# A change to a kernel

A Trainium2 kernel in raw Bass. Each change is traced through the code before it is run; then its result is given, and at the end why.

## The inputs

From the reference program:

~~~python
kernel_name = 'mk_xattn_ffn_d2_seqx_r8_37a8e2'
~~~

The reference program's inputs, by name, type and shape:

~~~text
x: float32 [16, 56, 256]
ctx_1024: float32 [16, 1500, 128]
L0_xattn_Wq: float32 [256, 256]
L0_xattn_bq: float32 [256]
L0_xattn_Wk: float32 [128, 256]
L0_xattn_bk: float32 [256]
L0_xattn_Wv: float32 [128, 256]
L0_xattn_bv: float32 [256]
L0_xattn_Wkv_dca: float32 [128, 512]
L0_xattn_bkv_dca: float32 [512]
L0_xattn_qn_w: float32 [16]
L0_xattn_qn_b: float32 [16]
L0_xattn_kn_w: float32 [16]
L0_xattn_kn_b: float32 [16]
L0_xattn_kn_dca_w: float32 [16]
L0_xattn_kn_dca_b: float32 [16]
L0_xattn_Wo: float32 [256, 256]
L0_xattn_bo: float32 [256]
L0_ffn_input_ids: int32 [4, 128]
L0_ffn_gate_w: float32 [16, 256]
L0_ffn_gate_b: float32 [16]
L0_ffn_W1: float32 [16, 176, 256]
L0_ffn_W3: float32 [16, 176, 256]
L0_ffn_W2: float32 [16, 256, 176]
L0_ffn_Ws1: float32 [176, 256]
L0_ffn_Ws3: float32 [176, 256]
L0_ffn_Ws2: float32 [256, 176]
L1_xattn_Wq: float32 [256, 2048]
L1_xattn_Wk: float32 [128, 2048]
L1_xattn_Wv: float32 [128, 2048]
L1_xattn_Wo: float32 [2048, 256]
L1_xattn_gq: float32 [128]
L1_xattn_gk: float32 [128]
L1_ffn_w_gate: float32 [832, 256]
L1_ffn_w_up: float32 [832, 256]
L1_ffn_w_down: float32 [256, 832]
~~~

## The kernel

This version passes the check below. Parts that the changes do not touch are left out, as marked.

~~~python
from contextlib import ExitStack
import numpy as np
import concourse.bass as bass
from concourse import mybir
F32 = mybir.dt.float32
BF16 = mybir.dt.bfloat16
F32R = mybir.dt.float32r
U32 = mybir.dt.uint32
ALU = mybir.AluOpType
ACT = mybir.ActivationFunctionType
X = mybir.AxisListType.X
P = 128
B, NQ, D = 16, 56, 256
C, H = 128, 16
HQ = H * NQ
HALF = HQ // 2
SEQ, DCA = 1500, 16
NK = 12
TT = 2 * NQ
NT = B // 2
T = B * NQ
HD0, HD1 = D // H, 128
# ... lines 23 to 25 left out
LASTF = FI - 6 * P
KR1 = SEQ - (NK - 1) * P
KR0 = KR1 - DCA
# ... lines 29 to 35 stand in the diff
def first_splits(nc, g, ctx):
    sb = lambda n, s, d=F32: ctx.enter_context(nc.sbuf_tensor(f"n_{n}", s, d))
    N = lambda n: g.sem(f"n_{n}")
    WN = H * HD1
# ... lines 40 to 44 left out
    g.yh, g.yl = [[sb(f"{n}{i}", [P, SEQ], F32R) for i in range(2)] for n in ("yh", "yl")]
# ... lines 46 to 63 left out
def split_first_weights(dve, g):
    by_head = lambda t: t.rearrange("p (h d) -> p h d", h=H)
# ... lines 66 to 80 left out
def phase_keys(nc, g):
    with ExitStack() as ctx:
        sb = lambda n, s, d=F32: ctx.enter_context(nc.sbuf_tensor(f"n_{n}", s, d))
        N = lambda n: g.sem(f"n_{n}")
        two = lambda n: [N(f"{n}{i}") for i in range(2)]
        KB, KH, TLAG = 6, 4, 6
        wh, wl, kvh, kvl, kbias = g.wh, g.wl, g.kvh, g.kvl, g.kbias
        yT, yh, yl = g.yT, g.yh, g.yl
        yT_in, y_high, y_split, w_split = g.yT_in, g.y_high, g.y_split, g.w_split
        sq = sb("sq", [P, 3, 1024])
# ... lines 91 to 94 left out
        slot = [ctx.enter_context(nc.psum_tensor(f"n_slot{i}", [P, 1024], F32)) for i in range(3)]
        kv = ctx.enter_context(nc.psum_tensor("n_kv", [P, 2 * D], F32))
        tp = ctx.enter_context(nc.psum_tensor("n_tp", [P, 2, P], F32))
        set_up = N("set_up")
        prod, slot_free, sq_free = N("prod"), N("slot_free"), N("sq_free")
        scaled, rooted, inverted = N("scaled"), N("rooted"), N("inverted")
        kv_psum, k_copied, k_biased, v_copied, squared, summed = [
            N(n) for n in ("kv_psum", "k_copied", "k_biased", "v_copied", "squared", "summed")]
        root0, inv0, k_hat, kT_psum, kT_copied = [N(n) for n in ("root0", "inv0", "k_hat", "kT_psum", "kT_copied")]
        y_stored, v_stored, k_stored = two("y_stored"), two("v_stored"), two("k_stored")
        block = ctx.enter_context(nc.Block())
        by_head = lambda t: t.rearrange("p (h d) -> p h d", h=H)
# ... lines 107 to 272 left out
        def _(dve):
# ... lines 274 to 277 left out
            def scale(b):
# ... lines 279 to 283 left out
            def step(b, i, pair):
                for j in range(NK):
                    def sums(s):
                        n, unit = rows1(j), 2 * (NK * b + j) + s
                        dve.wait_ge(slot_free, unit + 1)
                        dve.tensor_reduce(g.rk[0:n, b, j, 8 * s:8 * s + 8],
                                          sq[0:n, (2 * j + s) % 3, :].rearrange("p (h d) -> p h d", h=8), X, ALU.add)\
                            .then_inc(sq_free, 1)
# ... lines 292 to 296 left out
                    if held(c):
                        n, t = rows0(k), NK * c + k
                        dve.wait_ge(squared, t + 1)
                        dve.tensor_reduce(rs[0:n, k, :], by_head(ksq[0:n, k % 2, :]), X, ALU.add).then_inc(summed, 1)
                    c, _, k = behind(b, i, j, 3)
                    if held(c) and j % 2 == 1:
                        dve.wait_ge(root0, NK * c + k + 2)
                        dve.reciprocal(rs[:, k:k + 2, :], rs[:, k:k + 2, :]).then_inc(inv0, 2)
                    if held(b):
                        sums(1)
                    if held(b - 1):
                        if j == 1:
                            scale(b - 1)
                        if j == 9:
                            invert(b - 1, 0)
                            invert(b - 1, 3)
                        if j == 10:
# ... lines 314 to 320 stand in the diff
        ps = [ctx.enter_context(nc.psum_tensor(f"{name}_ps{i}", [P, 512], F32)) for i in range(4)]
# ... lines 322 to 327 stand in the diff
                dve.bn_stats(st[:, t, :], g.x[:, t, :]).then_inc(stats, 1)
            dve.wait_ge(stats, NT)
            for t in range(NT):
# ... lines 331 to 334 left out
            dve.reciprocal(rs[:, :], rs[:, :]).then_inc(std, 1)
            dve.wait_ge(std, 3)
            for t in range(NT):
                dve.tensor_scalar(g.xn[:, t, :], g.x[:, t, :], mv[:, t, 0:1], rs[:, t:t + 1],
                                  ALU.subtract, ALU.mult).then_inc(xn_ready, 1)
            for n in range(0, 4, 2):
                dve.wait_ge(tr, n + 1)
                dve.tensor_copy(g.xnT[:, n // 2, 0:HALF], ps[n][:, 0:HALF]).then_inc(copied, 1)
        @block.scalar
        def _(act):
            act.wait_ge(std, 1)
            act.activation(rs[:, :], rs[:, :], ACT.Sqrt).then_inc(std, 1)
            for n in range(1, 4, 2):
                act.wait_ge(tr, n + 1)
                act.activation(g.xnT[:, n // 2, HALF:T], ps[n][:, 0:HALF], ACT.Copy).then_inc(copied, 1)
        @block.tensor
        def _(pe):
            for n in range(4):
                k, half = n // 2, n % 2
                pe.wait_ge(xn_ready, 4 * half + 4)
                for t in range(4):
                    mm = pe.transpose(ps[n][:, t * TT:(t + 1) * TT],
                                      g.xn[:, 4 * half + t, k * P:(k + 1) * P], g.ident[0:TT, 0:TT])
                mm.then_inc(tr, 1)
def phase_queries0(nc, g):
    with ExitStack() as ctx:
        sb = lambda n, s, d=F32: ctx.enter_context(nc.sbuf_tensor(f"q0_{n}", s, d))
        S = lambda n: g.sem(f"q0_{n}")
        dif, wqa = sb("dif", [P, P]), sb("wqa", [P, 2, D])
        eps = sb("eps", [P, 1])
        qa, qc, sq, rq, qw = [[sb(f"{n}{i}", [P, T]) for i in range(2)] for n in ("qa", "qc", "sq", "rq", "qw")]
        q4 = sb("q4", [P, 4, T], F32R)
        ps = [ctx.enter_context(nc.psum_tensor(f"q0_ps{i}", [P, 2, 512], F32)) for i in range(4)]
        in_done = S("in_done")
        q_psum, q_ready, c_psum, c_ready, sq_ready = S("q_psum"), S("q_ready"), S("c_psum"), S("c_ready"), S("sq_ready")
        sum_psum, rooted, inverted = S("sum_psum"), S("rooted"), S("inverted")
        qn_ready, qs_ready = S("qn_ready"), S("qs_ready")
        eps_set, qw_ready, d_psum, high, split, stored = [
            S(n) for n in ("eps_set", "qw_ready", "d_psum", "high", "split", "stored")]
        block = ctx.enter_context(nc.Block())
        v2 = lambda t: t[:, :].rearrange("p (a n) -> p a n", a=2)
        v2n = lambda half, n: q4[:, 2 * half + n, :].rearrange("p (a n) -> p a n", a=2)
        @block.sync
        def _(sp):
            sp.dma_start(wqa[:, :, :], g.a["L0_Wq"]).then_inc(in_done, 16)
            sp.dma_start(g.cols[:, :, :], g.a["cols0"]).then_inc(in_done, 16)
            sp.dma_start(dif[:, :], g.a["dif"]).then_inc(in_done, 16)
            load_splits(sp, g)
            for half in range(2):
                sp.wait_ge(split, half + 1)
                for n in range(2 * half, 2 * half + 2):
                    sp.dma_start(g.qcdram[:, :, n, :].rearrange("b p q -> p b q"),
                                 q4[:, n, :].bitcast(F32).rearrange("p (b q) -> p b q", b=B)).then_inc(stored, 16)
            sp.wait_ge(stored, 64)
# ... lines 389 to 411 left out
        def _(pool):
            split_context(pool, g)
# ... lines 414 to 456 left out
def phase_dca(nc, g):
    NKD = B * DCA
    GB = 4
    with ExitStack() as ctx:
        sb = lambda n, s, d=F32: ctx.enter_context(nc.sbuf_tensor(f"d_{n}", s, d))
        S = lambda n: g.sem(f"d_{n}")
# ... lines 463 to 469 left out
        eps = sb("eps", [P, 1])
# ... lines 471 to 473 left out
        sc = [ctx.enter_context(nc.psum_tensor(f"d_sc{i}", [P, 1024], F32)) for i in range(2)]
        pt, pv = [ctx.enter_context(nc.psum_tensor(f"d_{n}", [P, 512], F32)) for n in ("pt", "pv")]
        po = [ctx.enter_context(nc.psum_tensor(f"d_po{i}", [P, 512], F32)) for i in range(2)]
        y_in, w_in, eps_set, rep_ready = S("y_in"), S("w_in"), S("eps_set"), S("rep_ready")
        k_psum, k_steps, v_var, rooted, kT_psum, kT_ready, km_ready = [
            S(n) for n in ("k_psum", "k_steps", "v_var", "rooted", "kT_psum", "kT_ready", "km_ready")]
# ... lines 480 to 482 left out
        block = ctx.enter_context(nc.Block())
# ... lines 484 to 486 left out
        def _(sp):
            sp.dma_start(ydT[:, :], g.a["ydT"]).then_inc(y_in, 16)
            sp.dma_start(wkd[:, :], g.a["L0_Wkd"]).then_inc(w_in, 16)
            sp.dma_start(wvd[:, :], g.a["L0_Wvd"]).then_inc(w_in, 16)
            load_first_keys(sp, g)
# ... lines 492 to 572 left out
        def _(pool):
            pool.memset(eps[:, :], 1e-6).then_inc(eps_set, 1)
            pool.wait_ge(y_in, 16)
            pool.tensor_copy(yrep[:, :, :, :], ydT[:, :].rearrange("p (b k) -> p b k", b=B).unsqueeze(2)
                             .broadcast_to([P, B, 8, DCA])).then_inc(rep_ready, 1)
        @block.vector
        def _(dve):
# ... lines 580 to 614 left out
            def shift(n):
                s3 = sc[n % 2][0:NQ, :].rearrange("p (m k) -> p m k", k=DCA)
                dve.wait_ge(s_psum, n + 1)
                dve.tensor_reduce(smax[n % 2][:, :], s3, X, ALU.max).then_inc(s_max, 1)
# ... lines 619 to 621 left out
                dve.tensor_tensor(p3(n), s3, along(smax[n % 2][:, :]), ALU.subtract).then_inc(s_ready, 1)
            shift(0)
            shift(1)
            for n in range(G):
                dve.wait_ge(p_ready, n + 1)
                dve.tensor_reduce(den[n % 2][:, :], p3(n), X, ALU.add).then_inc(p_sum, 1)
                dve.wait_ge(p_sum, n + 1)
                dve.reciprocal(den[n % 2][:, :], den[n % 2][:, :]).then_inc(p_inv, 1)
                dve.wait_ge(p_inv, n + 1)
                dve.tensor_tensor(p3(n), p3(n), along(den[n % 2][:, :]), ALU.mult).then_inc(pn_ready, 1)
                masked_values(2 * n + 1)
                if n + 1 < G:
# ... lines 634 to 795 stand in the diff
def load_rows(sp, g, b, i):
    sp.dma_start(g.y1[i][:, 0:NK - 1, 0:C],
                 g.a["ctx"][b, 0:(NK - 1) * P, :].rearrange("(j p) c -> p j c", p=P)).then_inc(g.y1_in[i], 16)
    sp.dma_start(g.y1[i][0:KR1, NK - 1, 0:C],
                 g.a["ctx"][b, (NK - 1) * P:SEQ, :]).then_inc(g.y1_in[i], 16)
def load_split(sp, g, b, i):
    sp.dma_start(g.yh[i][:, :].bitcast(F32), g.yhdram[b]).then_inc(g.ys_in[i], 16)
    sp.dma_start(g.yl[i][:, :].bitcast(F32), g.yldram[b]).then_inc(g.ys_in[i], 16)
# ... lines 804 to 807 left out
def phase_attention1(nc, g):
    rows = lambda j: P if j < NK - 1 else KR1
    LAG = 5
# ... lines 811 to 817 left out
    qd, od = g.qdram, g.odram
    with ExitStack() as ctx:
# ... lines 820 to 826 stand in the diff
        rden, on, oT = sb("rden", [P, FT]), sb("on", [P, FT, C]), sb("oT", [P, HQ])
        ring = [ctx.enter_context(nc.psum_tensor(f"a1_ring{i}", [P, 512], F32)) for i in range(RING)]
        tb = ctx.enter_context(nc.psum_tensor(f"a1_tb", [P, 512], F32))
        ob = [ctx.enter_context(nc.psum_tensor(f"a1_ob{i}", [P, 512], F32)) for i in range(3)]
        N = lambda n: g.sem(f"a1_{n}")
        q_in = N("q_in")
        one_set, q_high, q_split = N("one_set"), N("q_high"), N("q_split")
# ... lines 834 to 838 left out
        oT_ready, oT_copied, stored = N("oT_ready"), N("oT_copied"), N("stored")
        dve_shifted = N("dve_shifted")
        m_psum, m_copied = N("m_psum"), N("m_copied")
        block = ctx.enter_context(nc.Block())
        from_ = lambda b, least: not isinstance(b, int) or b >= least
        def steps(step):
            step(0, 0, 0, True, True, False, False)
            step(1, 0, 1, True, True, True, False)
            yield
            step(B - 2, B // 2 - 1, 0, True, True, True, True)
            step(B - 1, B // 2 - 1, 1, True, False, True, True)
            step(B, B // 2, 0, False, False, True, True)
            step(B + 1, B // 2, 1, False, False, False, True)
        @block.sync
        def _(sp):
            def load_queries(b, i):
                sp.dma_start(Q[:, :], qd[b]).then_inc(q_in, 16)
# ... lines 856 to 859 left out
                load_queries(b, i)
                load_split(sp, g, b, i)
# ... lines 862 to 868 stand in the diff
            with sp.Fori(0, B // 2 - 2) as u:
                for i in range(2):
# ... lines 871 to 877 left out
            sp.wait_ge(stored, 16 * (B // 2))
            sp.dma_start(g.ot0, od[0:B // 2].rearrange("b c n -> c b n")).then_inc(g.ot0_in, 16)
            sp.wait_ge(stored, 16 * B)
        @block.tensor
        def _(pe):
            def step(b, pair, i, front, nxt, back, end):
                def scores(j):
# ... lines 885 to 888 left out
                    for half in range(2):
# ... lines 890 to 899 left out
                        cols = slice(half * HALF, (half + 1) * HALF)
                        dst = ring[r][0:n, 0:HALF]
                        high, low = yh[i][:, j * P:j * P + n], yl[i][:, j * P:j * P + n]
# ... lines 903 to 945 left out
                def weights(lo, hi):
# ... lines 947 to 957 left out
                for j in range(NK):
# ... lines 959 to 973 left out
                    if back and j > LAG:
                        if j == LAG + 1:
                            pe.wait_ge(y1_in[1 - i], 32 * (pair + i))
# ... lines 977 to 987 left out
            for _ in s:
                pass
        @block.vector
# ... lines 991 to 997 stand in the diff
            def normalise(b):
                for k, (lo, hi) in enumerate(OI):
                    den = ob[k][:, 0:(hi - lo) * (C + 1)].rearrange("p (a n) -> p a n", n=C + 1)
                    ins = dve.reciprocal(rden[:, lo:hi], den[:, :, C])
                ins.then_inc(rden_ready, 1)
                dve.wait_ge(rden_ready, b - 1)
                for k, (lo, hi) in enumerate(OI):
                    den = ob[k][:, 0:(hi - lo) * (C + 1)].rearrange("p (a n) -> p a n", n=C + 1)
                    dve.tensor_tensor(on[:, lo:hi, :], den[:, :, 0:C],
                                      rden[:, lo:hi].unsqueeze(2).broadcast_to([P, hi - lo, C]), ALU.mult)\
                       .then_inc(on_ready, 1)
            def reduced(b, k):
                lo, hi = TI[k]
                dve.wait_ge(mT_ready, 2 * (b - 1) + k + 1)
                dve.tensor_reduce(mcol[:, lo:hi], tb[:, 0:(hi - lo) * P].rearrange("p (a n) -> p a n", n=P),
                                  X, ALU.max).then_inc(mT_taken, 1)
# ... lines 1014 to 1070 left out
            def step(b, pair, i, front, nxt, back, end):
                last = isinstance(b, int) and b == B
                if nxt:
                    low_q(b + 1, 1 - i)
                for j in range(NK):
                    n = rows(j)
                    if back and not (last and j in DVE_LAST) and not (isinstance(b, int) and b == B - 1 and j in DVE_END):
                        if j == 0 or last and j == 1:
                            pool.wait_ge(mb_ready, 2 * b)
                        pool.tensor_tensor(S[1 - i][0:n, j, :], S[1 - i][0:n, j, :], (Q if last else mb)[0:n, :], ALU.subtract)\
                            .then_inc(shifted, 1)
# ... lines 1082 to 1148 left out
    sb = lambda n, s: ctx.enter_context(nc.sbuf_tensor(f"a0_{n}", s, F32))
# ... lines 1150 to 1172 left out
def phase_attention0(nc, g):
# ... lines 1174 to 1179 left out
    with ExitStack() as ctx:
        sb = lambda n, s, d=F32: ctx.enter_context(nc.sbuf_tensor(f"a0_{n}", s, d))
        two = lambda n, s, d=F32: [sb(f"{n}{i}", s, d) for i in range(2)]
        N = lambda n: g.sem(f"a0_{n}")
# ... lines 1184 to 1191 left out
        sc = [ctx.enter_context(nc.psum_tensor(f"a0_sc{i}", [P, 512], F32)) for i in range(3)]
# ... lines 1193 to 1199 left out
        block = ctx.enter_context(nc.Block())
# ... lines 1201 to 1211 left out
        def _(sp):
            def step(p, i, pair):
                if held(p + 1) and held(p):
                    if later(p):
                        sp.wait_ge(p_used, NK * p)
                    load_values(sp, g, p + 1, 1 - i)
                if held(p + 2) and held(p + 1):
                    sp.wait_ge(k_low, 3 * (p + 1) + 3)
                    load_keys(sp, g, p + 2)
                if held(p + 3) and held(p + 1):
                    sp.wait_ge(ql_built, 2 * (p + 1) + 2)
                    sp.dma_start(qc[1 - i][:, :, :], g.qcdram[p + 3]).then_inc(qc_in[1 - i], 16)
            for p in (-2, -1, 0):
                step(p, p % 2, p // 2)
            with sp.Fori(0, B // 2 - 3) as u:
                step(2 * u + 1, 1, u)
                step(2 * u + 2, 0, u + 1)
            for p in range(B - 5, B):
                step(p, p % 2, p // 2)
# ... lines 1231 to 1320 left out
        def _(act):
            def high(b, i, chunk):
                lo, hi = CHUNKS[chunk]
                act.wait_ge(kT_in, 16 * b + 16)
                if chunk == 0 and later(b - 1):
                    act.wait_ge(s_ready, 2 * NK * (b - 1))
                act.activation(kh[i][:, :, lo:hi], kT[:, :, lo:hi], ACT.Copy).then_inc(k_high, 1)
            def step(p, i, pair):
                for s in range(NK):
                    if held(p):
                        n, t = rows(s), NK * p + s
                        for unit in range(2):
                            act.wait_ge(s_ready, 2 * t + unit + 1)
                            if unit == 0 and later(t - 3):
                                act.wait_ge(p_used, t - 3)
                            act.activation(pr[0:n, s % 4, unit, :], sc[(2 * s + unit) % 3][0:n, 0:HALF], ACT.Exp).then_inc(p_ready, 1)
                    if s < 3 and held(p + 1):
                        high(p + 1, 1 - i, s)
            run(act, step)
        @block.gpsimd
        def _(pool):
            def low(b, i, chunk):
                lo, hi = CHUNKS[chunk]
                pool.wait_ge(k_high, 3 * b + chunk + 1)
                pool.tensor_tensor(kl[i][:, :, lo:hi], kT[:, :, lo:hi], kh[i][:, :, lo:hi], ALU.subtract).then_inc(k_low, 1)
# ... lines 1346 to 1364 left out
            def step(p, i, pair):
                if held(p - 2):
                    divide(p - 2)
                for s in range(NK):
                    if s < 3 and held(p + 1):
                        low(p + 1, 1 - i, s)
                    if s in (6, 7) and held(p + 2):
                        spread_high(p + 2, i, pair + 1, s % 2)
                    if s in (8, 9) and held(p + 1):
                        spread_low(p + 1, 1 - i, s % 2)
# ... lines 1375 to 1426 left out
def phase_project0(nc, g):
    with ExitStack() as ctx:
        sb = lambda n, s, d=F32: ctx.enter_context(nc.sbuf_tensor(f"p0_{n}", s, d))
        N = lambda n: g.sem(f"p0_{n}")
        wr, wo, bv, bo, od, bvs = g.wr, g.wo, g.bv, g.bo, g.od, sb("bvs", [P, 2])
        po = [ctx.enter_context(nc.psum_tensor(f"p0_po{i}", [P, 512], F32)) for i in range(4)]
        w_in, b_in = g.w_in, g.b_in
        bias_ready, od_ready, o_psum, added = N("bias_ready"), N("od_ready"), N("o_psum"), N("added")
        block = ctx.enter_context(nc.Block())
# ... lines 1436 to 1466 left out
        sb = lambda n, s, d=F32: ctx.enter_context(nc.sbuf_tensor(f"p1_{n}", s, d))
# ... lines 1468 to 1471 left out
        ps = [ctx.enter_context(nc.psum_tensor(f"p1_ps{i}", [P, 512], F32)) for i in range(8)]
        ot_in = [g.ot0_in, N("ot_in1")]
        acc_ready, sum_ready, back, added = [N(n) for n in ("acc_ready", "sum_ready", "back", "added")]
        block = ctx.enter_context(nc.Block())
        @block.sync
        def _(sp):
            sp.dma_start(ot[1][:, :, :], g.odram[NB:B].rearrange("b c n -> c b n")).then_inc(ot_in[1], 16)
            load_ternary(sp, g)
# ... lines 1480 to 1502 left out
        def _(pool):
            pool.memset(g.wf[2][:, FT - 1, :], 0.0).then_inc(g.wd_zero, 1)
# ... lines 1505 to 1522 left out
        sb = lambda n, s, d=F32: ctx.enter_context(nc.sbuf_tensor(f"m_{n}", s, d))
        N = lambda n: g.sem(f"m_{n}")
        r3 = lambda n: sb(n, [TT, NT, E])
        gw, gb, eid, trash, low = g.router
# ... lines 1527 to 1540 left out
        ps = [ctx.enter_context(nc.psum_tensor(f"m_ps{i}", [P, 512], F32)) for i in range(8)]
# ... lines 1542 to 1545 left out
        lg_psum, act_steps, steps, count_psum = N("lg_psum"), N("act_steps"), N("router_steps"), N("count_psum")
        sh_psum, sh_tanh, sh_steps, sh_out, sh_added = N("sh_psum"), N("sh_tanh"), N("sh_steps"), N("sh_out"), N("sh_added")
        side = N("side_steps")
# ... lines 1549 to 1551 left out
        y_stored, summed = [N("y_stored0"), N("y_stored1")], N("summed")
        block = ctx.enter_context(nc.Block())
# ... lines 1554 to 1735 left out
            def step(ins):
                at[0] += 1
                ins.then_inc(steps, 1)
                dve.wait_ge(steps, at[0])
# ... lines 1740 to 1851 left out
    sb = lambda n, s, d=F32: ctx.enter_context(nc.sbuf_tensor(f"b_{n}", s, d))
    g.wf = [sb("wg", [P, 2, FI]), sb("wu", [P, 2, FI]), sb("wd", [P, FT, D])]
    g.wq = [sb("wgq", [P, 2, FI], BF16), sb("wuq", [P, 2, FI], BF16), sb("wdq", [P, FT, D], BF16)]
# ... lines 1855 to 1882 left out
def phase_bitlinear(nc, g):
    with ExitStack() as ctx:
        sb = lambda n, s, d=F32: ctx.enter_context(nc.sbuf_tensor(f"b_{n}", s, d))
        N = lambda n: g.sem(f"b_{n}")
        wq, wm, w_steps = g.wq, g.wm, g.w_steps
# ... lines 1888 to 1899 left out
        gu_psum, tanh_ready, h_steps, hT_psum, hT_ready, d_psum, added, stored = [
            N(n) for n in ("gu_psum", "tanh_ready", "h_steps", "hT_psum", "hT_ready", "d_psum", "added", "stored")]
        block = ctx.enter_context(nc.Block())
# ... lines 1903 to 1906 left out
        def _(sp):
            o = g.out.rearrange("b q d -> (b q) d").rearrange("(t p) d -> p t d", p=TT)
            for half in range(2):
                sp.wait_ge(added, 4 * half + 4)
                sp.dma_start(o[:, 4 * half:4 * half + 4, :], g.x[:, 4 * half:4 * half + 4, :]).then_inc(stored, 16)
            sp.wait_ge(stored, 32)
# ... lines 1913 to 2049 left out
        def _(sp):
            items = [(g.x, g.a["x"]), (g.ident, g.a["ident"]), (g.ones, g.a["ones"]),
                     (g.cen, g.a["cen"]), (g.blk, g.a["blk"]), (g.hmask, g.a["hmask"]), (g.bkdrow, g.a["bkd"])]
            for dst, src in items:
                sp.dma_start(dst[tuple(slice(None) for _ in dst.shape)], src).then_inc(loaded, 16)
            for dst, src in zip(g.router, ("gw", "gb", "eid", "trash", "low")):
                sp.dma_start(dst[tuple(slice(None) for _ in dst.shape)], g.a[src]).then_inc(g.router_in, 16)
            sp.wait_ge(loaded, 16 * len(items))
def build(nc, a, out):
    with ExitStack() as ctx:
        sb = lambda n, s, d=F32: ctx.enter_context(nc.sbuf_tensor(n, s, d))
        g = Shared()
        g.a, g.out = a, out
        g.sem = nc.alloc_semaphore
        g.x = sb("x", [TT, NT, D])
        g.rk = sb("rk", [P, B, NK, H])
        g.ident, g.ones = sb("ident", [P, P]), sb("ones", [P, P])
# ... lines 2067 to 2069 left out
        g.router_in = g.sem("router_in")
        g.qdram, g.odram = [nc.dram_tensor(f"{n}dram", [B, P, HQ], F32).ap() for n in ("q", "o")]
        g.qcdram = nc.dram_tensor("qcdram", [B, P, 4, NQ], F32).ap()
        g.kTdram = nc.dram_tensor("kTdram", [B, P, 2, SEQ0], F32).ap()
        g.vdram = nc.dram_tensor("vdram", [B, P, NK * H * (HD0 + 1)], F32).ap()
# ... lines 2075 to 2084 stand in the diff
            phase_setup(nc, g)
            with nc.sbuf_tensor("qs0", [P, T], F32) as qs0, nc.sbuf_tensor("qs1", [P, T], F32) as qs1, \
                    nc.sbuf_tensor("cols", [P, 2, 5], F32) as g.cols:
                g.qs = [qs0, qs1]
                with ExitStack() as splits:
# ... lines 2090 to 2095 left out
                phase_project0(nc, g)
                context.close()
            with_normed("l1", lambda: phase_moe(nc, g))
# ... lines 2099 to 2105 stand in the diff
                phase_project1(nc, g)
                with_normed("l3", lambda: phase_bitlinear(nc, g))
def laid_out(i):
    rows = lambda w: w.reshape(2, P, -1).transpose(1, 0, 2)
    wkv = np.concatenate([i["L0_xattn_Wk"], i["L0_xattn_Wv"]], 1).reshape(C, H, 2, HD0)
# ... lines 2111 to 2117 left out
    cols = np.stack([np.stack([bq[s], rep(i["L0_xattn_qn_w"]), rep(i["L0_xattn_qn_b"]),
# ... lines 2119 to 2129 left out
    a = {
# ... lines 2131 to 2136 left out
        "L0_Wk": wk0, "L0_Wkd": wkd, "L0_Wvd": wvd, "ydT": i["ctx_1024"][:, SEQ - DCA:].transpose(2, 0, 1).reshape(C, B * DCA), "bk0": np.broadcast_to(bk0, (P, D)), "bkd": bkd[None],
        "dif": dif, "sel": sel, "den1": den1, "cols0": cols.transpose(1, 0, 2),
        "L0_Wq": rows(i["L0_xattn_Wq"]),
        "L0_Wv": wv0,
        "bv0": np.stack([bv0.reshape(2, P).T, bvd.reshape(2, P).T], 1), "L0_Wo": rows(i["L0_xattn_Wo"]),
# ... lines 2142 to 2148 stand in the diff
    }
    kxn = lambda w: w.transpose(0, 2, 1).reshape(E + 1, 2, P, FF).transpose(2, 0, 1, 3)
    a["W13"] = np.stack([kxn(np.concatenate([i[f"L0_ffn_W{n}"], i[f"L0_ffn_Ws{n}"][None]])) for n in (1, 3)], 3)
# ... lines 2152 to 2176 left out
~~~

## The check

Each version is built for the chip and then run in the instruction-level simulator with its race detector on. The run must end, and the outputs must be finite and agree with the reference within bounds. A version can fail by a data race, a semaphore race, a deadlock, NaN or inf, wrong values, a read of memory that it has not written, or a refusal by the build. The simulator fills memory that was never written with NaN and refuses most reads of bytes that still belong to an earlier tile.

## Change 1, to the kernel above

~~~diff
--- before.py
+++ after.py
@@ -29,7 +29,8 @@
 SEQ0 = SEQ - DCA
 CHUNK = 4 * P
 RING = 4
-HEAD_GROUPS = [(0, 5), (5, 9), (9, 12), (12, 14), (14, 16)]
+HC = 4
+NC, NG = H // HC, H // 2
 MAGIC = 12582912.0
 class Shared:
     pass
@@ -314,7 +315,7 @@
                             invert(b - 1, 6)
                             invert(b - 1, 9)
             run(dve, step)
-def phase_layernorm(nc, g, name):
+def phase_layernorm(nc, g, name, weights=False):
     with ExitStack() as ctx:
         sb = lambda n, s, d=F32: ctx.enter_context(nc.sbuf_tensor(f"{name}_{n}", s, d))
         st, mv, rs = sb("st", [TT, NT, 6]), sb("mv", [TT, NT, 2]), sb("rs", [TT, NT])
@@ -322,6 +323,14 @@
         stats, std, xn_ready = g.sem(f"{name}_stats"), g.sem(f"{name}_std"), g.sem(f"{name}_xn_ready")
         tr, copied = g.sem(f"{name}_tr"), g.sem(f"{name}_copied")
         block = ctx.enter_context(nc.Block())
+        if weights:
+            @block.sync
+            def _(sp):
+                for c in range(2):
+                    load_wq(sp, g, c)
+            @block.gpsimd
+            def _(pool):
+                split_wq(pool, g, 0)
         @block.vector
         def _(dve):
             for t in range(NT):
@@ -634,162 +643,230 @@
                     masked_values(2 * n + 2)
                 if n + 2 < G:
                     shift(n + 2)
+def query_weights(nc, g, ctx):
+    sb = lambda n, s, d=F32: ctx.enter_context(nc.sbuf_tensor(f"q1_{n}", s, d))
+    g.wq = [sb(f"wq{i}", [P, 2, HC * HD1]) for i in range(2)]
+    g.wqh, g.wql = [[sb(f"{n}{i}", [P, 2, HC * HD1], F32R) for i in range(2)] for n in ("wqh", "wql")]
+    g.wq_in = [g.sem(f"q1_wq_in{i}") for i in range(2)]
+    g.wq_high, g.wq_split = g.sem("q1_wq_high"), g.sem("q1_wq_split")
+def load_wq(sp, g, c):
+    sp.dma_start(g.wq[c % 2][:, :, :], g.a["L1_Wq"][c]).then_inc(g.wq_in[c % 2], 16)
+def split_wq(pool, g, c):
+    w, high, low = g.wq[c % 2][:, :, :], g.wqh[c % 2][:, :, :], g.wql[c % 2][:, :, :]
+    pool.wait_ge(g.wq_in[c % 2], 16 * (c // 2) + 16)
+    pool.tensor_tensor(high, w, g.ones[:, 0:1].unsqueeze(1).broadcast_to([P, 2, HC * HD1]), ALU.mult).then_inc(g.wq_high, 1)
+    pool.wait_ge(g.wq_high, c + 1)
+    pool.tensor_tensor(low, w, high, ALU.subtract).then_inc(g.wq_split, 1)
 def phase_queries1(nc, g):
+    UNITS = NC * NT
+    TR, HL, BACK = 3, 4, NT + 4
     with ExitStack() as ctx:
         sb = lambda n, s, d=F32: ctx.enter_context(nc.sbuf_tensor(f"q1_{n}", s, d))
         S = lambda n: g.sem(f"q1_{n}")
-        two = lambda n, s: [sb(f"{n}{i}", s) for i in range(2)]
-        wq, wk, wks = two("wq", [P, 2, P]), two("wk", [P, C]), two("wks", [P, C])
         scale, eps = sb("scale", [P, 3]), sb("eps", [P, 1])
-        qT, sq, rq, qn = two("qT", [P, T]), two("sq", [P, T]), two("rq", [P, T]), two("qn", [P, T])
-        qall = sb("qall", [P, B, HQ])
-        ps = [ctx.enter_context(nc.psum_tensor(f"q1_ps{i}", [P, 2, 512], F32)) for i in range(4)]
-        pq, psum, pout = [ps[0], ps[1]], ps[2], ps[3]
-        wq_in, wk_in, sc_in = [S("wq_in0"), S("wq_in1")], [S("wk_in0"), S("wk_in1")], S("sc_in")
-        sc_ready, wk_ready = S("sc_ready"), S("wk_ready")
-        q_psum, q_ready, sq_ready = S("q_psum"), S("q_ready"), S("sq_ready")
-        sum_psum, rooted, inverted, qn_ready = S("sum_psum"), S("rooted"), S("inverted"), S("qn_ready")
-        out_psum, copied, stored = S("out_psum"), S("copied"), g.q_stored
-        q0_high, q0_split = S("q0_high"), S("q0_split")
-        FIRST = [(0, 13 * NQ), (13 * NQ, HQ)]
+        xh, xl = sb("xh", [P, 2, T], F32R), sb("xl", [P, 2, T], F32R)
+        wk = [sb(f"wk{i}", [P, HC, C]) for i in range(2)]
+        wks = sb("wks", [P, HC, C])
+        wkh, wkl = [[sb(f"{n}{i}", [P, HC, C], F32R) for i in range(2)] for n in ("wkh", "wkl")]
+        qh, ql = [[sb(f"{n}{i}", [P, HC, T], F32R) for i in range(2)] for n in ("qh", "ql")]
+        sq, ss = [sb(f"sq{i}", [TT, HC * HD1]) for i in range(2)], sb("ss", [TT, 4, HC])
+        qo = [sb(f"qo{i}", [P, B, 2 * NQ]) for i in range(2)]
+        qn = [g.xn[:, 2 * k:2 * k + 2, :].rearrange("p a n -> p (a n)") for k in range(4)]
+        pq = [ctx.enter_context(nc.psum_tensor(f"q1_pq{i}", [P, 512], F32)) for i in range(4)]
+        tp = [ctx.enter_context(nc.psum_tensor(f"q1_tp{i}", [P, 512], F32)) for i in range(2)]
+        po = [ctx.enter_context(nc.psum_tensor(f"q1_po{i}", [P, 512], F32)) for i in range(2)]
+        sc_in, wk_in, sc_ready = S("sc_in"), [S("wk_in0"), S("wk_in1")], S("sc_ready")
+        x_high, x_split = S("x_high"), S("x_split")
+        wk_scaled, wk_high, wk_split = S("wk_scaled"), S("wk_high"), S("wk_split")
+        q_psum, squared, summed, rooted, inverted, q_normed = [
+            S(n) for n in ("q_psum", "squared", "summed", "rooted", "inverted", "q_normed")]
+        qT_psum, q_high, q_low = S("qT_psum"), S("q_high"), S("q_low")
+        out_psum, copied, q0_high, q0_split = S("out_psum"), S("copied"), S("q0_high"), S("q0_split")
         block = ctx.enter_context(nc.Block())
-        v2 = lambda t: t[:, :].rearrange("p (a n) -> p a n", a=2)
-        LAG = 3
-        def steps(step):
-            for h in range(4):
-                step(h, h // 2, h % 2, True, h >= 1, h >= LAG)
-            yield
-            for h in range(H, H + LAG):
-                step(h, h // 2, h % 2, False, h == H, True)
+        v2 = lambda t, half: t[:, :, half * HALF:(half + 1) * HALF]
+        by_head = lambda t: t.rearrange("p (h d) -> p h d", h=HC)
+        def piece(u):
+            v = u - BACK
+            return (v, v // NT, v % NT // 2, v % 2) if v >= 0 else None
+        def load_wk(sp, c):
+            sp.dma_start(wk[c % 2][:, :, :], g.a["L1_WkT"][HC * c:HC * c + HC].rearrange("h d c -> d h c")).then_inc(wk_in[c % 2], 16)
         @block.sync
         def _(sp):
             with nc.allow_non_contiguous_dma(reason="columns of 128 scales"):
                 sp.dma_start(scale[:, 0:1], g.a["gq"]).then_inc(sc_in, 16)
                 sp.dma_start(scale[:, 1:2], g.a["gk"]).then_inc(sc_in, 16)
-            for i in range(2):
-                sp.dma_start(wq[i][:, :, :], g.a["L1_Wq"][i]).then_inc(wq_in[i], 16)
-                sp.dma_start(wk[i][:, :], g.a["L1_WkT"][i]).then_inc(wk_in[i], 16)
+            for c in range(2):
+                load_wk(sp, c)
             load_first_context(sp, g)
-            with sp.Fori(0, H // 2 - 1) as u:
-                for i in range(2):
-                    sp.wait_ge(q_psum, 2 * u + i + 1)
-                    sp.dma_start(wq[i][:, :, :], g.a["L1_Wq"][2 * u + i + 2]).then_inc(wq_in[i], 16)
-                    sp.wait_ge(wk_ready, 2 * u + i + 1)
-                    sp.dma_start(wk[i][:, :], g.a["L1_WkT"][2 * u + i + 2]).then_inc(wk_in[i], 16)
-            for lo, hi in HEAD_GROUPS:
-                cols = slice(lo * NQ, hi * NQ)
-                sp.wait_ge(copied, hi + 2)
-                sp.dma_start(g.qdram[:, :, cols].rearrange("b c n -> c b n"), qall[:, :, cols]).then_inc(stored, 16)
+            for c in range(2, NC):
+                sp.wait_ge(g.wq_split, c - 1)
+                load_wq(sp, g, c)
+                sp.wait_ge(wk_scaled, c - 1)
+                load_wk(sp, c)
+            for n in range(NG):
+                sp.wait_ge(copied, 4 * n + 4)
+                sp.dma_start(g.qdram[:, :, 2 * NQ * n:2 * NQ * (n + 1)].rearrange("b c n -> c b n"), qo[n % 2][:, :, :])\
+                    .then_inc(g.q_stored[n % 2], 16)
+        @block.gpsimd
+        def _(pool):
+            for c in range(NC):
+                if c:
+                    if c >= 2:
+                        pool.wait_ge(q_psum, NT * (c - 1))
+                    split_wq(pool, g, c)
+                pool.wait_ge(wk_scaled, c + 1)
+                if c >= 2:
+                    pool.wait_ge(out_psum, NT * (c - 1))
+                pool.tensor_tensor(wkh[c % 2][:, :, :], wks[:, :, :], g.ones[:, 0:1].unsqueeze(1).broadcast_to([P, HC, C]),
+                                   ALU.mult).then_inc(wk_high, 1)
+                pool.wait_ge(wk_high, c + 1)
+                pool.tensor_tensor(wkl[c % 2][:, :, :], wks[:, :, :], wkh[c % 2][:, :, :], ALU.subtract).then_inc(wk_split, 1)
         @block.tensor
         def _(pe):
-            def step(h, pair, i, front, middle, back):
-                if middle:
-                    pe.wait_ge(sq_ready, h)
-                    pe.wait_ge(rooted, h - 1)
-                    for n in range(2):
-                        mm = pe.matmul(psum[:, n, 0:HALF], g.ones[:, :], sq[1 - i][:, n * HALF:(n + 1) * HALF],
-                                       start=True, stop=True)
-                    mm.then_inc(sum_psum, 1)
-                if front:
-                    pe.wait_ge(wq_in[i], 16 * pair + 16)
-                    if not isinstance(h, int) or h >= 2:
-                        pe.wait_ge(q_ready, h - 1)
-                    for n in range(2):
-                        for k in range(2):
-                            mm = pe.matmul(pq[i][:, n, 0:HALF], wq[i][:, k, :],
-                                           g.xnT[:, k, n * HALF:(n + 1) * HALF], start=(k == 0), stop=(k == 1))
-                    mm.then_inc(q_psum, 1)
-                if back:
-                    pe.wait_ge(qn_ready, h - LAG + 1)
-                    pe.wait_ge(wk_ready, h - LAG + 1)
-                    pe.wait_ge(copied, h - LAG + 2)
-                    for n in range(2):
-                        mm = pe.matmul(pout[:, n, 0:HALF], wks[1 - i][:, :], qn[1 - i][:, n * HALF:(n + 1) * HALF],
-                                       start=True, stop=True)
-                    mm.then_inc(out_psum, 1)
-            s = steps(step)
-            next(s)
-            with pe.Fori(0, H // 2 - 2) as u:
-                for i in range(2):
-                    step(2 * u + 4 + i, u + 2, i, True, True, True)
-            for _ in s:
-                pass
+            def project(u):
+                c, t = u // NT, u % NT
+                if t == 0:
+                    pe.wait_ge(g.wq_split, c + 1)
+                if c == 0 and t % 4 == 0:
+                    pe.wait_ge(x_split, t // 4 + 1)
+                if u >= 4:
+                    pe.wait_ge(q_normed, u - 3)
+                cols = slice(t * TT, (t + 1) * TT)
+                for k in range(2):
+                    high, low = xh[:, k, cols], xl[:, k, cols]
+                    pe.matmul(pq[u % 4][0:TT, :], high, g.wqh[c % 2][:, k, :], start=(k == 0), stop=False)
+                    pe.matmul(pq[u % 4][0:TT, :], high, g.wql[c % 2][:, k, :], start=False, stop=False)
+                    mm = pe.matmul(pq[u % 4][0:TT, :], low, g.wqh[c % 2][:, k, :], start=False, stop=(k == 1))
+                mm.then_inc(q_psum, 1)
+            def turn(u):
+                pe.wait_ge(q_normed, u + 1)
+                if u >= 2:
+                    pe.wait_ge(q_low, u - 1)
+                for h in range(HC):
+                    mm = pe.transpose(tp[u % 2][:, h * TT:(h + 1) * TT], qn[u % 4][:, h * HD1:(h + 1) * HD1],
+                                      g.ident[0:TT, 0:TT])
+                mm.then_inc(qT_psum, 1)
+            def back(v, c, h, half):
+                if v % NT == 0:
+                    pe.wait_ge(wk_split, c + 1)
+                    pe.wait_ge(q_low, NT * (c + 1))
+                if v >= 2:
+                    pe.wait_ge(copied, v - 1)
+                high, low = v2(qh[c % 2], half)[:, h, :], v2(ql[c % 2], half)[:, h, :]
+                dst = po[v % 2][:, 0:HALF]
+                pe.matmul(dst, wkh[c % 2][:, h, :], high, start=True, stop=False)
+                pe.matmul(dst, wkh[c % 2][:, h, :], low, start=False, stop=False)
+                pe.matmul(dst, wkl[c % 2][:, h, :], high, start=False, stop=True).then_inc(out_psum, 1)
+            for u in range(UNITS + BACK):
+                if u < UNITS:
+                    project(u)
+                if 0 <= u - TR < UNITS:
+                    turn(u - TR)
+                if piece(u):
+                    back(*piece(u))
         @block.scalar
         def _(act):
-            act.wait_ge(sc_ready, 2)
-            def first_high(part, heads):
-                lo, hi = FIRST[part]
-                act.wait_ge(copied, heads + 2)
-                act.activation(g.Qh[0][:, lo:hi], qall[:, 0, lo:hi], ACT.Copy).then_inc(q0_high, 1)
-            def step(h, pair, i, front, middle, back):
-                if middle:
-                    act.wait_ge(sum_psum, h)
-                    if not isinstance(h, int) or h >= 3:
-                        act.wait_ge(qn_ready, h - 2)
-                    act.activation(v2(rq[1 - i]), psum[:, :, 0:HALF], ACT.Sqrt, scale=1.0 / HD1, bias=eps[:, 0:1])\
-                       .then_inc(rooted, 1)
-                if front:
-                    act.wait_ge(q_psum, h + 1)
-                    if not isinstance(h, int) or h >= 2:
-                        act.wait_ge(qn_ready, h - 1)
-                    act.activation(sq[i][:, :].rearrange("p (a n) -> p a n", a=2), pq[i][:, :, 0:HALF], ACT.Square)\
-                       .then_inc(sq_ready, 1)
-                    act.activation(v2(qT[i]), pq[i][:, :, 0:HALF], ACT.Copy).then_inc(q_ready, 1)
-                if back:
-                    act.wait_ge(out_psum, h - LAG + 1)
-                    for n in range(2):
-                        ins = act.activation(qall[:, 8 * n:8 * n + 8, bass.ds((h - LAG) * NQ, NQ)],
-                                             pout[:, n, 0:HALF].rearrange("p (b q) -> p b q", q=NQ), ACT.Copy)
-                    ins.then_inc(copied, 1)
-                if isinstance(h, int) and h >= H:
-                    if h == H:
-                        first_high(0, 13)
-                    if h == H + LAG - 1:
-                        first_high(1, H)
-            s = steps(step)
-            next(s)
-            with act.Fori(0, H // 2 - 2) as u:
-                for i in range(2):
-                    step(2 * u + 4 + i, u + 2, i, True, True, True)
-            for _ in s:
-                pass
+            for half in range(2):
+                act.activation(v2(xh, half), v2(g.xnT, half), ACT.Copy).then_inc(x_high, 1)
+            act.wait_ge(sc_ready, 1)
+            def square(u):
+                act.wait_ge(q_psum, u + 1)
+                if u >= 2:
+                    act.wait_ge(summed, u - 1)
+                act.activation(sq[u % 2][:, :], pq[u % 4][0:TT, :], ACT.Square).then_inc(squared, 1)
+            def root(u):
+                act.wait_ge(summed, u + 1)
+                act.activation(ss[:, u % 4, :], ss[:, u % 4, :], ACT.Sqrt, scale=1.0 / HD1, bias=eps[0:TT, 0:1])\
+                   .then_inc(rooted, 1)
+            def high(u):
+                c, t = u // NT, u % NT
+                act.wait_ge(qT_psum, u + 1)
+                if t == 0 and c >= 2:
+                    act.wait_ge(out_psum, NT * (c - 1))
+                act.activation(qh[c % 2][:, :, t * TT:(t + 1) * TT],
+                               tp[u % 2][:, 0:HC * TT].rearrange("p (h n) -> p h n", h=HC), ACT.Copy).then_inc(q_high, 1)
+            def out(v, c, h, half):
+                n, side = v // 4, h % 2
+                act.wait_ge(out_psum, v + 1)
+                if v % 4 == 0 and n >= 2:
+                    act.wait_ge(g.q_stored[n % 2], 16 * (n // 2))
+                    act.wait_ge(q0_split, n - 1)
+                act.activation(qo[n % 2][:, 8 * half:8 * half + 8, side * NQ:(side + 1) * NQ],
+                               po[v % 2][:, 0:HALF].rearrange("p (b q) -> p b q", q=NQ), ACT.Copy).then_inc(copied, 1)
+                if v % 4 == 3:
+                    act.wait_ge(copied, v)
+                    act.activation(g.Qh[:, 2 * NQ * n:2 * NQ * (n + 1)], qo[n % 2][:, 0, :], ACT.Copy).then_inc(q0_high, 1)
+            for u in range(UNITS + BACK):
+                if u < UNITS:
+                    square(u)
+                if 0 <= u - 1 < UNITS:
+                    root(u - 1)
+                if 0 <= u - HL < UNITS:
+                    high(u - HL)
+                if piece(u):
+                    out(*piece(u))
         @block.vector
         def _(dve):
+            for half in range(2):
+                dve.wait_ge(x_high, half + 1)
+                dve.tensor_tensor(v2(xl, half), v2(g.xnT, half), v2(xh, half), ALU.subtract).then_inc(x_split, 1)
             dve.memset(eps[:, :], 1e-5).then_inc(sc_ready, 1)
-            dve.wait_ge(sc_in, 32)
-            dve.tensor_scalar(scale[:, 2:3], scale[:, 0:1], scale[:, 1:2], HD1 ** -0.5,
-                              ALU.mult, ALU.mult).then_inc(sc_ready, 1)
-            dve.wait_ge(sc_ready, 2)
-            with dve.Fori(0, H // 2) as u:
-                for i in range(2):
-                    h = 2 * u + i
-                    dve.wait_ge(rooted, h + 1)
-                    dve.reciprocal(rq[i][:, :], rq[i][:, :]).then_inc(inverted, 1)
-                    dve.wait_ge(wk_in[i], 16 * u + 16)
-                    dve.wait_ge(copied, h + 1)
-                    dve.tensor_scalar(wks[i][:, :], wk[i][:, :], scale[:, 2:3], None, ALU.mult).then_inc(wk_ready, 1)
-            for part, (lo, hi) in enumerate(FIRST):
-                dve.wait_ge(q0_high, part + 1)
-                dve.tensor_tensor(g.Ql[0][:, lo:hi], qall[:, 0, lo:hi], g.Qh[0][:, lo:hi], ALU.subtract).then_inc(q0_split, 1)
-        @block.gpsimd
-        def _(pool):
-            pool.sem_inc(copied, 2)
-            with pool.Fori(0, H // 2) as u:
-                for i in range(2):
-                    h = 2 * u + i
-                    pool.wait_ge(inverted, h + 1)
-                    pool.wait_ge(copied, h + 1)
-                    pool.tensor_tensor(qn[i][:, :], qT[i][:, :], rq[i][:, :], ALU.mult).then_inc(qn_ready, 1)
+            def sums(u):
+                dve.wait_ge(squared, u + 1)
+                if u >= 4:
+                    dve.wait_ge(q_normed, u - 3)
+                dve.tensor_reduce(ss[:, u % 4, :], by_head(sq[u % 2][:, :]), X, ALU.add).then_inc(summed, 1)
+            def normalise(u):
+                dve.wait_ge(rooted, u + 1)
+                dve.reciprocal(ss[:, u % 4, :], ss[:, u % 4, :]).then_inc(inverted, 1)
+                dve.wait_ge(inverted, u + 1)
+                if u >= 4:
+                    dve.wait_ge(qT_psum, u - 3)
+                dve.tensor_tensor(by_head(qn[u % 4]), by_head(pq[u % 4][0:TT, :]),
+                                  ss[:, u % 4, :].unsqueeze(2).broadcast_to([TT, HC, HD1]), ALU.mult).then_inc(q_normed, 1)
+            def low(u):
+                c, t = u // NT, u % NT
+                dve.wait_ge(q_high, u + 1)
+                cols = slice(t * TT, (t + 1) * TT)
+                dve.tensor_tensor(ql[c % 2][:, :, cols], tp[u % 2][:, 0:HC * TT].rearrange("p (h n) -> p h n", h=HC),
+                                  qh[c % 2][:, :, cols], ALU.subtract).then_inc(q_low, 1)
+            def scale_keys(c):
+                if c == 0:
+                    dve.wait_ge(sc_in, 32)
+                    dve.tensor_scalar(scale[:, 2:3], scale[:, 0:1], scale[:, 1:2], HD1 ** -0.5,
+                                      ALU.mult, ALU.mult).then_inc(sc_ready, 1)
+                    dve.wait_ge(sc_ready, 2)
+                dve.wait_ge(wk_in[c % 2], 16 * (c // 2) + 16)
+                if c:
+                    dve.wait_ge(wk_split, c)
+                dve.tensor_scalar(wks[:, :, :], wk[c % 2][:, :, :], scale[:, 2:3], None, ALU.mult).then_inc(wk_scaled, 1)
+            def first_low(n):
+                dve.wait_ge(q0_high, n + 1)
+                cols = slice(2 * NQ * n, 2 * NQ * (n + 1))
+                dve.tensor_tensor(g.Ql[:, cols], qo[n % 2][:, 0, :], g.Qh[:, cols], ALU.subtract).then_inc(q0_split, 1)
+            for u in range(UNITS + BACK):
+                if u < UNITS:
+                    sums(u)
+                if 0 <= u - 1 < UNITS:
+                    normalise(u - 1)
+                if 0 <= u - HL < UNITS:
+                    low(u - HL)
+                if u < UNITS and u % NT == 3:
+                    scale_keys(u // NT)
+                if piece(u) and piece(u)[0] % 4 == 3:
+                    first_low(piece(u)[0] // 4)
 def first_context(nc, g, ctx):
     sb = lambda n, s, d=F32: ctx.enter_context(nc.sbuf_tensor(f"a1_{n}", s, d))
-    g.yh, g.yl = [[sb(f"{n}{i}", [P, SEQ], F32R) for i in range(2)] for n in ("yh", "yl")]
+    g.yh, g.yl = [[sb(f"{n}0", [P, SEQ], F32R)] for n in ("yh", "yl")]
     g.y1 = [sb(f"y1{i}", [P, NK, C + 1]) for i in range(2)]
-    g.Qh, g.Ql = [[sb(f"{n}{i}", [P, HQ], F32R) for i in range(2)] for n in ("Qh", "Ql")]
+    g.Qh, g.Ql = [sb(f"{n}0", [P, HQ], F32R) for n in ("Qh", "Ql")]
     g.ys_in, g.y1_in = [[g.sem(f"a1_{n}_in{i}") for i in range(2)] for n in ("ys", "y1")]
-    g.q_stored = g.sem("q1_stored")
+    g.q_stored = [g.sem(f"q1_stored{i}") for i in range(2)]
 def output_weights(nc, g, ctx):
     sb = lambda n, s: ctx.enter_context(nc.sbuf_tensor(f"p1_{n}", s, F32))
     g.S0, g.M = sb("S0", [P, NK, HQ]), sb("M", [P, H, D])
+    for m, n in ((g.yh, "yh"), (g.yl, "yl")):
+        m.append(ctx.enter_context(nc.sbuf_tensor(f"a1_{n}1", [P, SEQ], F32R)))
     g.wv = sb("wv", [P, H, C])
     g.ot0 = g.S0[:, 0:B // 2, :]
     g.wo_in, g.wv_in, g.ot0_in = g.sem("p1_wo_in"), g.sem("p1_wv_in"), g.sem("p1_ot0_in")
@@ -820,7 +897,7 @@
         sb = lambda n, s, d=F32: ctx.enter_context(nc.sbuf_tensor(f"a1_{n}", s, d))
         two = lambda n, s, d=F32: [sb(f"{n}{i}", s, d) for i in range(2)]
         yh, yl, y1, ys_in, y1_in = g.yh, g.yl, g.y1, g.ys_in, g.y1_in
-        Q, Qh, Ql = sb("Q", [P, HQ]), g.Qh, g.Ql
+        Q, Qh, Ql = sb("Q", [P, HQ]), [g.Qh, sb("Qh1", [P, HQ], F32R)], [g.Ql, sb("Ql1", [P, HQ], F32R)]
         S = [g.S0, sb("S1", [P, NK, HQ])]
         mx, mb = two("mx", [P, HQ]), sb("mb", [P, HQ])
         mcol, diag = sb("mcol", [P, FT]), sb("diag", [P, HQ])
@@ -862,7 +939,8 @@
             def refill(b, i):
                 sp.wait_ge(p_used, NK * (b - 1))
                 load_rows(sp, g, b, i)
-            sp.wait_ge(g.q_stored, 16 * len(HEAD_GROUPS))
+            for i in range(2):
+                sp.wait_ge(g.q_stored[i], 8 * NG)
             load_next(1, 1)
             load_next(2, 0)
             sp.dma_start(g.M[:, :, :], g.a["L1_Wo"].rearrange("h d n -> d h n")).then_inc(g.wo_in, 16)
@@ -991,7 +1069,8 @@
         def _(dve):
             for i in range(2):
                 dve.memset(y1[i][:, :, C:C + 1], 1.0).then_inc(one_set, 1)
-            dve.wait_ge(g.q_stored, 16 * len(HEAD_GROUPS))
+            for i in range(2):
+                dve.wait_ge(g.q_stored[i], 8 * NG)
             def shift(b, k, j, by):
                 n = rows(j)
                 dve.tensor_tensor(S[k][0:n, j, :], S[k][0:n, j, :], by[0:n, :], ALU.subtract).then_inc(dve_shifted, 1)
@@ -2075,10 +2154,10 @@
         g.xbuf = nc.dram_tensor("xbuf", [E * CAP + 2 * T, D], F32).ap()
         g.ybuf = nc.dram_tensor("ybuf", [E * CAP, D], F32).ap()
         g.yhdram, g.yldram = [nc.dram_tensor(f"{n}dram", [B, P, SEQ], F32).ap() for n in ("yh", "yl")]
-        def with_normed(name, *phases):
+        def with_normed(name, *phases, weights=False):
             with nc.sbuf_tensor(f"{name}_xn", [TT, NT, D], F32) as g.xn, \
                     nc.sbuf_tensor(f"{name}_xnT", [P, 2, T], F32) as g.xnT:
-                phase_layernorm(nc, g, name)
+                phase_layernorm(nc, g, name, weights)
                 for phase in phases:
                     phase()
         with nc.cleanup_on_exit(), ExitStack() as context:
@@ -2099,7 +2178,9 @@
         with nc.cleanup_on_exit():
             with ExitStack() as weights:
                 first_context(nc, g, weights)
-                with_normed("l2", lambda: phase_queries1(nc, g))
+                with ExitStack() as context:
+                    query_weights(nc, g, context)
+                    with_normed("l2", lambda: phase_queries1(nc, g), weights=True)
                 output_weights(nc, g, weights)
                 phase_attention1(nc, g)
                 ternary_weights(nc, g, weights)
@@ -2142,7 +2223,7 @@
         "L0_WoR": woR.reshape(P, 4, D),
         "bo0": np.broadcast_to(i["L0_xattn_bo"], (TT, D)),
         "L1_Wk": i["L1_xattn_Wk"],
-        "L1_Wq": i["L1_xattn_Wq"].reshape(2, P, H, P).transpose(2, 1, 0, 3),
+        "L1_Wq": i["L1_xattn_Wq"].reshape(2, P, NC, HC * HD1).transpose(2, 1, 0, 3),
         "L1_WkT": i["L1_xattn_Wk"].T.reshape(H, P, C),
         "gq": i["L1_xattn_gq"][:, None], "gk": i["L1_xattn_gk"][:, None],
         "L1_WvT": i["L1_xattn_Wv"].T.reshape(H, P, C), "L1_Wo": i["L1_xattn_Wo"].reshape(H, P, D),
~~~

### Trace

1. Hunks in order.
 - Constants: HEAD_GROUPS goes; HC=4, NC=4, NG=8 come.
 - `phase_layernorm` gains SP and Pool streams (`load_wq`, `split_wq`).
 - `query_weights`, `load_wq` and `split_wq` are new: q1_wq/wqh/wql, wq_in, wq_high, wq_split.
 - `phase_queries1` is rewritten: pq (4 banks), tp (2), po (2), qn views of g.xn, about 25 semaphores.
 - `first_context` holds one yh/yl, one Qh/Ql and two q_stored.
 - `output_weights` appends yh[1] and yl[1].
 - `phase_attention1` allocates Qh1/Ql1 and has two q_stored waits on SP and on DVE.
 - `with_normed`, `build` and the L1_Wq layout change.

2. Numbers: TT=112, NT=8, T=896, HALF=448, UNITS=32, BACK=12, 44 trips. PSUM is 4+2+2 tiles of 2 KiB, exactly 8 banks. A pq output is [112,512], one bank, and tp and po use 448 columns.

3. Does SBUF fit? Bytes per partition:
 - query_weights: 6×4096 = 24576.
 - xn and xnT: 15360.
 - xh/xl: 14336.
 - wk, wks, wkh/wkl: 4096+2048+8192.
 - qh/ql: 57344.
 - sq and ss: 4160.
 - qo: 14336.

 That is about 144448, and with first_context (31552) about 176000. In attention1 the printed part alone is 31552 + 79584 (S0, M, yh1/yl1, wv) + Q/Qh1/Ql1 10752 + S1 43008 + mx/mb/diag 14336 + on/oT 7168, about 186400. That set is unchanged in total from the passing version and sits over the same globals, so the new phase is smaller than one that fits.

4. Weight chunks. `load_wq` for c=2 follows `sp.wait_ge(g.wq_split, c - 1)`, value 1, so wq[0] has been read twice. `split_wq` c=2 follows `pool.wait_ge(q_psum, NT * (c - 1))` = 8, so all matmuls on chunk 0 are done, then waits for wq_in[0] ≥ 32. Each wq_in has one DMA in flight. The low part waits for wq_high ≥ c+1. Pool touches SBUF only. The layout reshape(2,P,4,512).transpose(2,1,0,3) gives [4,P,2,512], matching the tile. The later `g.wq` of `ternary_weights` is assigned after this use.

5. Projection, u=0, 4, 31. PE waits for wq_split ≥ c+1 and, in chunk 0, x_split 1 and 2 at t=0 and 4; each half holds four 112-column tiles. At u=4 it waits for q_normed ≥ 1, so pq[0] has been normalised, which itself follows the square through summed and rooted. Start is only at k=0's first matmul and stop only at the last. Could ACT and DVE meet in one pq bank? `normalise` waits for rooted, which follows summed and squared, so no.

6. sq, ss and qn slots. `square` u=2 waits for summed ≥ 1; `sums` u=4 waits for q_normed ≥ 1; `normalise` u=4 waits for qT_psum ≥ 1 before rewriting qn[0]. The in-place reciprocal is followed by a wait on inverted, which the Trainium skill's VectorE page requires, since program order does not make a same-engine read-after-write safe. qn is [112,512] over two xn slices; layernorm's transposes ended with the previous block.

7. Turn and split. `turn(2)` waits for q_low ≥ 1; low waits for q_high, so both readers of tp[0] are done. `high(16)` waits for out_psum ≥ 8 before rewriting qh[0], and `low(16)` inherits it via q_high. Each DVE instruction has at most one PSUM input.

8. Key weights. wks is single: `scale_keys(c)` waits for wk_split ≥ c. wkh[c%2] waits for out_psum ≥ 8(c-1). The reload of wk[0] waits for wk_scaled ≥ 1. All closed.

9. Can the engines lock?
 - At u=12 PE needs q_low ≥ 8, from DVE trip 11, whose turn(7) is at PE trip 10.
 - At u=24 PE needs wq_split ≥ 4; Pool must first finish c=2, needing wk_scaled ≥ 3 (DVE trip 19) and out_psum ≥ 8 (PE trip 19).
 - At DVE trip 27 scale_keys(3) needs wk_split ≥ 3, already reachable, and wk_in[1] ≥ 32, whose SP waits (wq_split 2, wk_scaled 2) were met near trip 11.
 - Last: v=24 at u=36 needs wk_split ≥ 4, with Pool waiting for out_psum ≥ 16 (PE trip 27).
 - ACT at trip u=12+4n waits for q0_split ≥ n-1, made at DVE trip 4n+7. DVE's first_low needs ACT's same trip, which needs only DVE trip u-1.

 Every edge points backwards.

10. `act.wait_ge(copied, v)` comes just after the copy numbered v: one short? At v=3 it guarantees copies 0 to 2. The Qh copy reads `qo[n % 2][:, 0, :]`, batch 0, written only with half=0: v=0 and v=2. Copy 3 writes batches 8 to 15, which are other bytes. The count is enough. Columns: v//4 = 2c + h//2 and side = h%2 give heads 2n and 2n+1, matching `2 * NQ * n`.

11. Stores. SP waits for copied ≥ 4n+4. qo slot reuse at n=2 waits for q_stored[0] ≥ 16 and q0_split ≥ 1. Each q_stored receives four increments of 16, so 64 = 8·NG.

12. Stores 6 and 7 may still be in flight when the block ends. What overwrites qo? By the sums of step 3 qo begins about 130128 bytes into the region after first_context. In attention1 that falls in the tail of S1, mx and mb, and the first bytes after them. SP waits for both stores before loading queries 1, so S1 in step 1 is behind it. DVE waits before its other work beyond the y1 memsets. The first writer of mx lies in omitted lines. The maxima feed the DVE `reduced`, and mb can only follow it. No printed line has another engine write mx first; a residual doubt remains.

13. yh[1] and yl[1] now exist only after queries. Their loads come with `load_next(1, 1)`, printed after the q_stored waits; the first-context loader's body is left out. The list is appended before attention1 binds it, and Qh/Ql become [g.Qh, Qh1] and [g.Ql, Ql1], with index 0 filled by ACT and DVE over all eight 112-column groups.

14. Values: the three-term F32R product keeps high·high, high·low and low·high. RMS scale 1/128, eps 1e-5 and the gq·gk·128^-0.5 factor are unchanged, and po is WkT-scaled by q as before.

15. Weighing: no cycle, stale slot or misshapen operand appears. The riskiest new access is the reuse of qo's bytes by attention1 while the last stores are in flight, closed in the printed code by the paired `wait_ge(g.q_stored[i], 8 * NG)` on SP and DVE. A race there is the main alternative; the forecast is a pass.

Verdict before the run: it passes the check (chance of passing: 77 in 100).

### Result

The version passed the check. It also gave the right result on a Trainium2 chip.

## Why change 1 passed

A near version failed with a semaphore race:

~~~text
SemaphoreRace: Pool (I-13558) waits for semaphore $106 q1_wq_in >= 16, which can be met by SP (I-13553) (incremented it to 16) and also by SP (I-13554) (incremented it to 32): on hardware the wait may pass after either.
~~~

From that version to this one (the hunks that bear on the fault; 3 others are left out):

~~~diff
--- before.py
+++ after.py
@@ -648,10 +648,11 @@
     g.wq = [sb(f"wq{i}", [P, 2, HC * HD1]) for i in range(2)]
     g.wqh, g.wql = [[sb(f"{n}{i}", [P, 2, HC * HD1], F32R) for i in range(2)] for n in ("wqh", "wql")]
-    g.wq_in, g.wq_high, g.wq_split = g.sem("q1_wq_in"), g.sem("q1_wq_high"), g.sem("q1_wq_split")
+    g.wq_in = [g.sem(f"q1_wq_in{i}") for i in range(2)]
+    g.wq_high, g.wq_split = g.sem("q1_wq_high"), g.sem("q1_wq_split")
 def load_wq(sp, g, c):
-    sp.dma_start(g.wq[c % 2][:, :, :], g.a["L1_Wq"][c]).then_inc(g.wq_in, 16)
+    sp.dma_start(g.wq[c % 2][:, :, :], g.a["L1_Wq"][c]).then_inc(g.wq_in[c % 2], 16)
 def split_wq(pool, g, c):
     w, high, low = g.wq[c % 2][:, :, :], g.wqh[c % 2][:, :, :], g.wql[c % 2][:, :, :]
-    pool.wait_ge(g.wq_in, 16 * c + 16)
+    pool.wait_ge(g.wq_in[c % 2], 16 * (c // 2) + 16)
     pool.tensor_tensor(high, w, g.ones[:, 0:1].unsqueeze(1).broadcast_to([P, 2, HC * HD1]), ALU.mult).then_inc(g.wq_high, 1)
     pool.wait_ge(g.wq_high, c + 1)
@@ -675,5 +676,5 @@
         tp = [ctx.enter_context(nc.psum_tensor(f"q1_tp{i}", [P, 512], F32)) for i in range(2)]
         po = [ctx.enter_context(nc.psum_tensor(f"q1_po{i}", [P, 512], F32)) for i in range(2)]
-        sc_in, wk_in, sc_ready = S("sc_in"), S("wk_in"), S("sc_ready")
+        sc_in, wk_in, sc_ready = S("sc_in"), [S("wk_in0"), S("wk_in1")], S("sc_ready")
         x_high, x_split = S("x_high"), S("x_split")
         wk_scaled, wk_high, wk_split = S("wk_scaled"), S("wk_high"), S("wk_split")
@@ -689,5 +690,5 @@
             return (v, v // NT, v % NT // 2, v % 2) if v >= 0 else None
         def load_wk(sp, c):
-            sp.dma_start(wk[c % 2][:, :, :], g.a["L1_WkT"][HC * c:HC * c + HC].rearrange("h d c -> d h c")).then_inc(wk_in, 16)
+            sp.dma_start(wk[c % 2][:, :, :], g.a["L1_WkT"][HC * c:HC * c + HC].rearrange("h d c -> d h c")).then_inc(wk_in[c % 2], 16)
         @block.sync
         def _(sp):
@@ -706,5 +707,5 @@
                 sp.wait_ge(copied, 4 * n + 4)
                 sp.dma_start(g.qdram[:, :, 2 * NQ * n:2 * NQ * (n + 1)].rearrange("b c n -> c b n"), qo[n % 2][:, :, :])\
-                    .then_inc(g.q_stored, 16)
+                    .then_inc(g.q_stored[n % 2], 16)
         @block.gpsimd
         def _(pool):
@@ -789,5 +790,5 @@
                 act.wait_ge(out_psum, v + 1)
                 if v % 4 == 0 and n >= 2:
-                    act.wait_ge(g.q_stored, 16 * (n - 1))
+                    act.wait_ge(g.q_stored[n % 2], 16 * (n // 2))
                     act.wait_ge(q0_split, n - 1)
                 act.activation(qo[n % 2][:, 8 * half:8 * half + 8, side * NQ:(side + 1) * NQ],
@@ -836,5 +837,5 @@
                                       ALU.mult, ALU.mult).then_inc(sc_ready, 1)
                     dve.wait_ge(sc_ready, 2)
-                dve.wait_ge(wk_in, 16 * c + 16)
+                dve.wait_ge(wk_in[c % 2], 16 * (c // 2) + 16)
                 if c:
                     dve.wait_ge(wk_split, c)
~~~

The place most easily broken was the weight loading. In layernorm, SP issues `load_wq` for c=0 and c=1 with no wait between them, so two DMAs are in flight together.

In the near version both incremented one `g.wq_in`, and Pool waited for `16 * c + 16`, which is 16 for c=0. The message names that pair: SP (I-13553) and SP (I-13554) can each meet the value. The deciding rule comes from the message and is backed by the Trainium skill's DMA page: engines finish independently, so two DMAs in flight on one semaphore can fill each other's count, and each in-flight slot that is waited for alone needs its own.

Now `then_inc(g.wq_in[c % 2], 16)` and `16 * (c // 2) + 16` give each slot its semaphore. The c=2 load follows `sp.wait_ge(g.wq_split, c - 1)`, so c=0 has landed and been read before wq_in[0] rises again.

The other listed hunks make the same split for `wk_in` and `q_stored`. `load_wk` for c=0 and 1 is also issued back to back. Nothing printed keeps two stores from overlapping, while the old ACT wait was `16 * (n - 1)`. Those two would likely have been flagged as well; not run.

The trace in hindsight. Step 4 decided it: "Each wq_in has one DMA in flight", recounted as 16 for c=0 and 32 for c=2, with the c=2 load after wq_split ≥ 1. Step 11 counts q_stored rightly: four stores of 16 each make 64. Step 9 uses a wk_in value, and step 8 calls the key weights closed without naming wk_in, neither testing overlap; its slot split closes that.

Step 9 is false in "Every edge points backwards": `sums(u)` waits for `square(u)` of the same trip, and `low` for `high`. The true fact is that no edge reaches a later trip.

Steps 12 and 13 rest on left-out lines, step 12 also on an assumed placement; 130128 recounts. The pass and the correct chip result settle the doubt about qo's bytes for the runs made.

To carry over. When a change double-buffers DMA loads or stores, check each completion semaphore for two transfers in flight of which a wait counts only one. A wait that counts them all is safe; otherwise give each slot its own semaphore, with a transfer that a wait does not count ordered after that wait or after the landing of those it counts.
